# A change to a kernel

A Trainium2 kernel in raw Bass. Each change is traced through the code before it is run; then its result is given, and at the end why.

## The inputs

From the reference program:

~~~python
kernel_name = 'mk_adj_resnorm_d1_adj_r2_a13a8f'
_drawn_inputs = setup_inputs
def setup_inputs(seed: int=0):
    np.random.seed(seed)
    _w = jnp.asarray
    def _rec_inputs():
        import jax
        import jax.numpy as jnp
        _gk = jax.random.key(seed)
        x = -0.0001538 + 1 * jax.random.normal(jax.random.fold_in(_gk, 1), (128, 128, 384), jnp.float32)
        _a = jax.random.bernoulli(jax.random.fold_in(_gk, 2), 0.0625, (128, 128, 128))
        _a = jnp.logical_or(_a, jnp.swapaxes(_a, -1, -2))
        _a = jnp.logical_or(_a, jnp.eye(128, dtype=bool))
        _af = _a.astype(jnp.float32)
        _af = _af * jax.random.uniform(jax.random.fold_in(_gk, 3), (128, 128, 128), jnp.float32, 0.05, 4.42607)
        adj = _af
        return (x, adj)
    x, adj = _rec_inputs()
    def _L0_gnn_setup():
        import jax, jax.numpy as jnp
        import numpy as np
        NUM_HEADS = 12
        HIDDEN = 384
        HEAD = HIDDEN // NUM_HEADS
        SCALE = HIDDEN ** (-0.5)
        key = jax.random.key(seed)
        ks = jax.random.split(key, 8)
        B, N = (16, 256)
        std = HIDDEN ** (-0.5)
        return {'x': jax.random.normal(ks[0], (B, N, HIDDEN), dtype=jnp.float32), 'encoding_bias': jax.random.normal(ks[1], (B, N, N), dtype=jnp.float32), 'Wq': jax.random.normal(ks[2], (HIDDEN, HIDDEN), dtype=jnp.float32) * std, 'Wk': jax.random.normal(ks[3], (HIDDEN, HIDDEN), dtype=jnp.float32) * std, 'Wv': jax.random.normal(ks[4], (HIDDEN, HIDDEN), dtype=jnp.float32) * std, 'bv': jax.random.normal(ks[5], (HIDDEN,), dtype=jnp.float32) * 0.01, 'Wo': jax.random.normal(ks[6], (HIDDEN, HIDDEN), dtype=jnp.float32) * std, 'bo': jax.random.normal(ks[7], (HIDDEN,), dtype=jnp.float32) * 0.01}
    _L0_gnn_all = _L0_gnn_setup()
    _L0_gnn_in = {k: v for k, v in _L0_gnn_all.items() if k in ('Wq', 'Wk', 'Wv', 'bv', 'Wo', 'bo')}
    del _L0_gnn_all
    return {'x': x, 'adj': adj, 'L0_gnn_Wq': _L0_gnn_in['Wq'], 'L0_gnn_Wk': _L0_gnn_in['Wk'], 'L0_gnn_Wv': _L0_gnn_in['Wv'], 'L0_gnn_bv': _L0_gnn_in['bv'], 'L0_gnn_Wo': _L0_gnn_in['Wo'], 'L0_gnn_bo': _L0_gnn_in['bo']}
def setup_inputs(seed=0):
    import zlib
    import numpy as np
    out = dict(_drawn_inputs(seed))
    spreads = {}
    factors = {'L0_gnn_bv': 5.273, 'L0_gnn_bo': 5.82}
    for name, (base, spread) in spreads.items():
        noise = np.random.default_rng([zlib.crc32(name.encode()), seed]).standard_normal(out[name].shape)
        drawn = base * np.exp(spread * noise) if base else spread * noise
        out[name] = jnp.asarray(drawn.astype(out[name].dtype))
    for name, factor in factors.items():
        out[name] = (out[name] * factor).astype(out[name].dtype)
    return out
~~~

## The kernel

This version passes the check below. Parts that the changes do not touch are left out, as marked.

~~~python
import concourse.bass as bass
from concourse import mybir
from contextlib import ExitStack
BATCH, N, HIDDEN, HEADS = 128, 128, 384, 12
HEAD = HIDDEN // HEADS
P = 128
CHUNKS = HIDDEN // P
ROWS = P // HEAD
QUAD = 4
QUADS = BATCH // QUAD
TOK = QUAD * N
QK = 2 * CHUNKS
HALF = HEADS // 2
SCALE = float(HIDDEN) ** -0.5
EPS = 1e-5
# ... lines 16 to 22 stand in the diff
PAIR = 2 * N
PAIR_QUADS = (QUADS - 1,)
LAST = QUADS - 1
TAIL = BATCH - 10
def pair_blocks(n):
# ... lines 28 to 33 stand in the diff
    ACT = mybir.ActivationFunctionType
    ALU = mybir.AluOpType
    AX = mybir.AxisListType
    ctx = ExitStack()
    with ctx:
        def sb(name, shape, dt=f32):
            return ctx.enter_context(nc.sbuf_tensor(name, shape, dt))
        def bank(name):
            return ctx.enter_context(nc.psum_tensor(name, [P, 512], f32))
        def sem(name):
            return ctx.enter_context(nc.semaphore(name))
        x_sb = [sb(f"x_sb{p}", [P, QUAD, HIDDEN]) for p in range(2)]
        adj_sb = [sb(f"adj_sb{p}", [P, QUAD, N]) for p in range(2)]
        xT_raw = sb("xT_raw", [P, CHUNKS, TOK])
        xT_hi = [sb(f"xT_hi{p}", [P, CHUNKS, TOK], f32r) for p in range(2)]
        xT_lo = [sb(f"xT_lo{p}", [P, CHUNKS, TOK], f32r) for p in range(2)]
        qkT = [sb(f"qkT{p}", [P, QK, TOK]) for p in range(2)]
        v_sb = [sb(f"v_sb{p}", [P, QUAD, HIDDEN]) for p in range(2)]
        neg_a = [sb(f"neg_a{p}", [P, HEADS, N]) for p in range(2)]
        neg_max = [sb(f"neg_max{p}", [P, HEADS]) for p in range(2)]
        row_sum = [sb(f"row_sum{p}", [P, HEADS]) for p in range(2)]
        probs = [sb(f"probs{p}", [P, HEADS, N]) for p in range(2)]
        fold = sb("fold", [P, HEADS, N // 2])
        neg_sum = sb("neg_sum", [P, HEADS])
# ... lines 58 to 64 stand in the diff
        stats = sb("stats", [P, 6])
        mean_var = sb("mean_var", [P, 2])
        var_eps = sb("var_eps", [P, 1])
        minus_half = sb("minus_half", [P, 1])
        inv_std = sb("inv_std", [P, 1])
        out_sb = sb("out_sb", [P, QUAD, HIDDEN])
        w_raw = sb("w_raw", [P, CHUNKS, 4 * HIDDEN])
        w_hi = sb("w_hi", [P, CHUNKS, 4 * HIDDEN], f32r)
        w_lo = sb("w_lo", [P, CHUNKS, 4 * HIDDEN], f32r)
# ... lines 74 to 80 stand in the diff
        b_loaded = sem("b_loaded")
        xT_loaded = sem("xT_loaded")
        x_loaded = [sem(f"x_loaded{p}") for p in range(2)]
        adj_loaded = [sem(f"adj_loaded{p}") for p in range(2)]
        out_stored = [sem(f"out_stored{b}") for b in range(QUAD)]
        ident_steps = sem("ident_steps")
        w_hi_done = sem("w_hi_done")
        w_lo_done = sem("w_lo_done")
        xT_hi_done = sem("xT_hi_done")
        xT_lo_done = sem("xT_lo_done")
        qk_psum = sem("qk_psum")
        qk_done = sem("qk_done")
        v_psum = sem("v_psum")
        v_done = sem("v_done")
        scores_psum = sem("scores_psum")
        neg_a_done = sem("neg_a_done")
        exp_done = sem("exp_done")
        fold_done = sem("fold_done")
        mask_steps = sem("mask_steps")
        scale_done = sem("scale_done")
        probs_done = sem("probs_done")
        pT_psum = sem("pT_psum")
        pT_done = sem("pT_done")
        oT_psum = sem("oT_psum")
        oT_hi_done = sem("oT_hi_done")
        oT_lo_done = sem("oT_lo_done")
        y_psum = sem("y_psum")
        y_read = sem("y_read")
        ln_steps = sem("ln_steps")
        inv_std_done = sem("inv_std_done")
        out_done = sem("out_done")
        xb_done = sem("xb_done")
        block = ctx.enter_context(nc.Block())
        @block.sync
        def _(sp):
            for b in range(QUAD):
                sp.sem_inc(out_stored[b], 16)
            def load_x(q):
                sp.dma_start(x_sb[q % 2][:, :, :], x[bass.ds(QUAD * q, QUAD), :, :]
                             .rearrange("b n f -> n b f")).then_inc(x_loaded[q % 2], 16)
            def load_adj(q):
                sp.dma_start(adj_sb[q % 2][:, :, :], adj[bass.ds(QUAD * q, QUAD), :, :]
                             .rearrange("b n m -> n b m")).then_inc(adj_loaded[q % 2], 16)
            def load_xT(q):
                sp.dma_start(xT_raw[:, :, :], xT[bass.ds(q, 1), :, :, :]
                             .rearrange("q p c t -> p (q c) t")).then_inc(xT_loaded, 16)
            load_xT(0)
            for i, w in enumerate((wq_t, wk_t, wv_t, wo_t)):
                sp.dma_start(w_raw[:, :, i * HIDDEN:(i + 1) * HIDDEN],
                             w.rearrange("(c p) o -> p c o", p=P)).then_inc(w_loaded[i], 16)
            for vec, tile in ((bv, bv_sb), (bo, bo_sb)):
                sp.dma_start(tile[:, :], vec.rearrange("(a f) -> a f", a=1).broadcast_to([P, HIDDEN]))\
                  .then_inc(b_loaded, 16)
            load_adj(0)
            load_adj(1)
            sp.wait_ge(xT_lo_done, CHUNKS)
            load_xT(1)
            load_x(0)
            load_x(1)
            sp.wait_ge(xT_lo_done, 2 * CHUNKS)
# ... lines 141 to 147 stand in the diff
                    sp.dma_start(out[bass.ds(QUAD * q + b, 1), :, :].rearrange("b n f -> n (b f)"),
                                 out_sb[:, b, :]).then_inc(out_stored[b], 16)
                    if b == 1 and q + 2 < QUADS:
                        sp.wait_ge(neg_a_done, 16 * q + 16)
                        load_adj(q + 2)
                if q + 2 < QUADS:
                    load_x(q + 2)
            for b in range(QUAD):
                sp.wait_ge(out_stored[b], 16 * (QUADS + 1))
        @block.tensor
        def _(pe):
            def split_product(dst, stat_hi, stat_lo, mov_hi, mov_lo):
                for c in range(CHUNKS):
                    nc.tensor.matmul(dst, stat_hi(c), mov_hi(c), start=(c == 0), stop=False)
                    nc.tensor.matmul(dst, stat_hi(c), mov_lo(c), start=False, stop=False)
                    last = nc.tensor.matmul(dst, stat_lo(c), mov_hi(c), start=False, stop=(c == CHUNKS - 1))
                return last
            def project_qk(q, n, turn):
                p = q % 2
                if q not in PAIR_QUADS:
                    split_product(turn_bank[turn][:, :],
                                  lambda c: w_hi[:, c, n * P:(n + 1) * P], lambda c: w_lo[:, c, n * P:(n + 1) * P],
                                  lambda c: xT_hi[p][:, c, :], lambda c: xT_lo[p][:, c, :]).then_inc(qk_psum, 1)
                    return
                tok = pair_tokens(n)
                for i, k in enumerate(pair_blocks(n)):
                    last = split_product(turn_bank[turn][:, i * PAIR:(i + 1) * PAIR],
                                         lambda c: w_hi[:, c, k * P:(k + 1) * P],
                                         lambda c: w_lo[:, c, k * P:(k + 1) * P],
                                         lambda c: xT_hi[p][:, c, tok], lambda c: xT_lo[p][:, c, tok])
                last.then_inc(qk_psum, 1)
            def project_v(t, turn):
                p, tok = (t // QUAD) % 2, slice((t % QUAD) * N, (t % QUAD + 1) * N)
                split_product(turn_bank[turn][:, 0:HIDDEN],
                              lambda c: xT_hi[p][:, c, tok], lambda c: xT_lo[p][:, c, tok],
                              lambda c: w_hi[:, c, 2 * HIDDEN:3 * HIDDEN],
                              lambda c: w_lo[:, c, 2 * HIDDEN:3 * HIDDEN]).then_inc(v_psum, 1)
            def scores(t):
                p, tok = (t // QUAD) % 2, slice((t % QUAD) * N, (t % QUAD + 1) * N)
                if t > 0:
                    pe.wait_ge(neg_a_done, 4 * t)
# ... lines 189 to 195 stand in the diff
            def transpose_probs(t, pair):
                pe.wait_ge(probs_done, 2 * t + pair + 1)
                for r in range(2):
                    trio = 2 * pair + r
                    if pair == 1:
                        pe.wait_ge(pT_done, 4 * t + r + 1)
                    for c in range(CHUNKS):
                        last = nc.tensor.transpose(pT_bank[r][:, c * N:(c + 1) * N],
                                                   probs[t % 2][:, 3 * trio + c, :], ident[:, :])
                    last.then_inc(pT_psum, 1)
            def attend(t):
# ... lines 207 to 295 stand in the diff
                attend(t + 2)
# ... lines 297 to 356 stand in the diff
                project_out(t + 9)
            pe.wait_ge(ident_steps, 2)
            for _ in range(WARM_UP):
                nc.tensor.transpose(turn_bank[0][:, 0:P], ident[:, :], ident[:, :])
            pe.wait_ge(xT_lo_done, CHUNKS)
            for k in range(QK):
                if k <= CHUNKS:
                    pe.wait_ge(w_lo_done, k + 1)
                if k >= 2:
                    pe.wait_ge(qk_done, k - 1)
                project_qk(0, k, k % 2)
            pe.wait_ge(qk_done, QK)
            scores(0)
            pe.wait_ge(w_lo_done, len(W_PARTS))
            project_v(0, 0)
            project_v(1, 1)
            scores(1)
            pe.wait_ge(xT_lo_done, 2 * CHUNKS)
            pe.wait_ge(v_done, 2)
            project_qk(1, 0, 1)
            project_qk(1, 1, 0)
            pe.wait_ge(qk_done, QK + 1)
            project_qk(1, 2, 1)
            transpose_probs(0, 0)
            transpose_probs(0, 1)
            pe.wait_ge(qk_done, QK + 2)
            for q in range(LAST - 2):
                first_half(q)
                second_half(q)
            first_half(LAST - 2)
            last_graphs()
        @block.scalar
        def _(act):
            def keep_xT_hi(q, c):
                act.wait_ge(xT_loaded, 16 * q + 16)
                nc.scalar.activation(xT_hi[q % 2][:, c, :], xT_raw[:, c, :], ACT.Copy).then_inc(xT_hi_done, 1)
            def keep_w_hi(part):
                cols, factor = W_PARTS[part]
                act.wait_ge(w_loaded[cols.start // HIDDEN], 16)
                nc.scalar.activation(w_hi[:, :, cols], w_raw[:, :, cols], ACT.Copy, scale=factor)\
                    .then_inc(w_hi_done, 1)
            def keep_qk(q, n, turn):
                act.wait_ge(qk_psum, QK * q + n + 1)
                if q not in PAIR_QUADS:
                    nc.scalar.activation(qkT[q % 2][:, n, :], turn_bank[turn][:, :], ACT.Copy)\
                        .then_inc(qk_done, 1)
                    return
                blocks = pair_blocks(n)
                nc.scalar.activation(qkT[q % 2][:, blocks[0]:blocks[1] + 1, pair_tokens(n)],
                                     turn_bank[turn][:, :].rearrange("p (k n) -> p k n", k=2), ACT.Copy)\
                    .then_inc(qk_done, 1)
            def exp_trio(t, trio):
                act.wait_ge(neg_a_done, 4 * t + trio + 1)
                for u in range(CHUNKS * trio, CHUNKS * (trio + 1)):
                    last = nc.scalar.activation(probs[t % 2][:, u, :], neg_a[t % 2][:, u, :], ACT.Exp,
                                                bias=neg_max[t % 2][:, u:u + 1], scale=-1.0,
                                                accum_out=row_sum[t % 2][:, u:u + 1])
# ... lines 414 to 439 stand in the diff
                if more2:
# ... lines 441 to 449 stand in the diff
                    keep_qk(LAST, 4, turn)
                if more2:
                    exp_trio(t + 2, 2)
                if more:
                    keep_pT(t + 1, 2)
# ... lines 455 to 468 stand in the diff
                    keep_qk(LAST, 2, turn)
                if t == TAIL + 4:
                    keep_qk(LAST, 3, turn)
                if t == TAIL + 5:
                    keep_qk(LAST, 5, turn)
                if b == 1 and has_after:
                    keep_xT_hi(q + 2, 2)
            for c in range(CHUNKS):
                keep_xT_hi(0, c)
            for part in range(4):
                keep_w_hi(part)
            for k in range(QK):
                keep_qk(0, k, k % 2)
                if k < 2:
                    keep_w_hi(4 + k)
                if k >= CHUNKS:
                    keep_xT_hi(1, k - CHUNKS)
            for trio in range(4):
                exp_trio(0, trio)
            keep_qk(1, 0, 1)
            for trio in range(2):
                exp_trio(1, trio)
            keep_qk(1, 1, 0)
            keep_pT(0, 0)
            keep_pT(0, 1)
            keep_qk(1, 2, 1)
            keep_pT(0, 2)
            keep_pT(0, 3)
            for trio in range(2, 4):
                exp_trio(1, trio)
            for t in range(BATCH):
                graph(t)
        @block.vector
        def _(dve):
            def keep_xT_lo(q, c):
                dve.wait_ge(xT_hi_done, CHUNKS * q + c + 1)
                nc.vector.tensor_tensor(xT_lo[q % 2][:, c, :], xT_raw[:, c, :],
                                        xT_hi[q % 2][:, c, :].bitcast(f32), ALU.subtract).then_inc(xT_lo_done, 1)
            def keep_w_lo(part):
                dve.wait_ge(w_hi_done, part + 1)
                cols, factor = W_PARTS[part]
                nc.vector.scalar_tensor_tensor(out=w_lo[:, :, cols], in0=w_raw[:, :, cols],
                                               scalar=factor,
                                               in1=w_hi[:, :, cols].bitcast(f32), op0=ALU.mult,
                                               op1=ALU.subtract).then_inc(w_lo_done, 1)
            def keep_v(t, turn):
                dve.wait_ge(v_psum, t + 1)
                nc.vector.tensor_tensor(v_sb[(t // QUAD) % 2][:, t % QUAD, :], turn_bank[turn][:, 0:HIDDEN],
                                        bv_sb[:, :], ALU.add).then_inc(v_done, 1)
            def bias_trio(t, trio):
                q, b = t // QUAD, t % QUAD
                if b == 0 and trio == 0:
                    dve.wait_ge(adj_loaded[q % 2], 16 * (q // 2 + 1))
                dve.wait_ge(scores_psum, 4 * t + trio + 1)
# ... lines 523 to 529 stand in the diff
            def mask_sum(t, half):
                u = slice(HALF * half, HALF * (half + 1))
                dve.wait_ge(fold_done, 2 * t + half + 1)
                nc.vector.tensor_reduce(neg_sum[:, u], fold[:, u, :], AX.X, ALU.add).then_inc(mask_steps, 1)
            def mask_reciprocal(t, half):
                u = slice(HALF * half, HALF * (half + 1))
                dve.wait_ge(exp_done, 4 * t + 2 * half + 2)
                nc.vector.reciprocal(inv_sum[:, u], row_sum[t % 2][:, u]).then_inc(mask_steps, 1)
            def mask_live(t, half):
                u = slice(HALF * half, HALF * (half + 1))
                dve.wait_ge(mask_steps, MASK_STEPS * t + 3 * half + 1)
                nc.vector.tensor_tensor(live[:, u], neg_max[t % 2][:, u], neg_sum[:, u],
                                        ALU.logical_or).then_inc(mask_steps, 1)
            def mask_scale(t, half):
                u = slice(HALF * half, HALF * (half + 1))
                dve.wait_ge(mask_steps, MASK_STEPS * t + 3 * half + 3)
                nc.vector.tensor_tensor(row_scale[:, u], live[:, u], inv_sum[:, u], ALU.mult)\
                    .then_inc(scale_done, 1)
            def mask_half(t, half):
                for step in (mask_sum, mask_reciprocal, mask_live, mask_scale):
# ... lines 550 to 563 stand in the diff
                nc.vector.bn_stats(stats[:, :], y_sb[:, :]).then_inc(ln_steps, 1)
            def mean_variance(t):
                dve.wait_ge(ln_steps, LN_STEPS * t + 1)
                nc.vector.bn_aggr(mean_var[:, :], stats[:, :]).then_inc(ln_steps, 1)
            def add_eps(t):
                dve.wait_ge(ln_steps, LN_STEPS * t + 2)
                nc.vector.tensor_scalar(var_eps[:, :], mean_var[:, 1:2], EPS, None, ALU.add)\
                    .then_inc(ln_steps, 1)
            def normalise(t):
                dve.wait_ge(inv_std_done, t + 1)
                dve.wait_ge(out_stored[t % QUAD], 16 * (t // QUAD) + 16)
                nc.vector.tensor_scalar(out_sb[:, t % QUAD, :], y_sb[:, :], mean_var[:, 0:1], inv_std[:, 0:1],
# ... lines 576 to 592 stand in the diff
                    keep_xT_lo(q + 2, 2)
                if b % 2 == 0 and t <= TAIL:
                    keep_v(t + 2, turn)
                if TAIL + 2 <= t <= TAIL + 4:
                    keep_v(t + 2, turn)
                if TAIL + 6 <= t < BATCH - 1:
# ... lines 599 to 615 stand in the diff
            for part in range(len(W_PARTS)):
                keep_w_lo(part)
            for c in range(CHUNKS):
                keep_xT_lo(1, c)
            dve.wait_ge(b_loaded, 32)
            for trio in range(4):
                bias_trio(0, trio)
            keep_v(0, 0)
            keep_v(1, 1)
            mask_half(0, 0)
            for trio in range(4):
                bias_trio(1, trio)
            mask_half(0, 1)
            mask_half(1, 0)
            mask_half(1, 1)
            for t in range(BATCH):
                graph(t)
        @block.gpsimd
        def _(pool):
            def add_bo(t):
                q = t // QUAD
                if t % QUAD == 0:
                    pool.wait_ge(x_loaded[q % 2], 16 * (q // 2 + 1))
                nc.gpsimd.tensor_tensor(x_sb[q % 2][:, t % QUAD, :], x_sb[q % 2][:, t % QUAD, :], bo_sb[:, :],
                                        ALU.add).then_inc(xb_done, 1)
            def fold_half(t, half):
                u = slice(HALF * half, HALF * (half + 1))
                pool.wait_ge(neg_a_done, 4 * t + 2 * half + 2)
                nc.gpsimd.tensor_tensor(fold[:, u, :], neg_a[t % 2][:, u, 0:N // 2],
                                        neg_a[t % 2][:, u, N // 2:N], ALU.add).then_inc(fold_done, 1)
            def scale_half(t, half):
                u = slice(HALF * half, HALF * (half + 1))
                pool.wait_ge(scale_done, 2 * t + half + 1)
                nc.gpsimd.tensor_tensor(probs[t % 2][:, u, :], probs[t % 2][:, u, :],
                                        row_scale[:, u].unsqueeze(2).broadcast_to([P, HALF, N]),
                                        ALU.mult).then_inc(probs_done, 1)
            def inverse_std(t):
                pool.wait_ge(ln_steps, LN_STEPS * t + 3)
# ... lines 654 to 668 stand in the diff
                                    base=0, pattern=[[-1, P]], channel_multiplier=1).then_inc(ident_steps, 1)
            nc.gpsimd.memset(minus_half[:, :], -0.5).then_inc(ident_steps, 1)
            pool.wait_ge(ident_steps, 3)
            pool.wait_ge(b_loaded, 32)
            add_bo(0)
            for t in range(2):
                for half in range(2):
                    fold_half(t, half)
                for half in range(2):
                    scale_half(t, half)
            for t in range(BATCH):
                graph(t)
_OUT = "out_dram"
def kernel(x, adj, L0_gnn_Wq, L0_gnn_Wk, L0_gnn_Wv, L0_gnn_bv, L0_gnn_Wo, L0_gnn_bo):
    import numpy as np
    import concourse.bacc as bacc
    from concourse.bass_utils import run_bass_kernel_spmd
    x_quads = np.asarray(x).reshape(QUADS, QUAD, N, CHUNKS, P)
    arrays = {
        "x_dram": np.ascontiguousarray(x),
        "xT_dram": np.ascontiguousarray(x_quads.transpose(0, 4, 3, 1, 2)).reshape(QUADS, P, CHUNKS, TOK),
        "adj_dram": np.ascontiguousarray(adj),
        "wq_t_dram": np.ascontiguousarray(np.asarray(L0_gnn_Wq).T),
        "wk_t_dram": np.ascontiguousarray(np.asarray(L0_gnn_Wk).T),
        "wv_t_dram": np.ascontiguousarray(np.asarray(L0_gnn_Wv).T),
        "wo_t_dram": np.ascontiguousarray(np.asarray(L0_gnn_Wo).T),
        "bv_dram": np.ascontiguousarray(L0_gnn_bv), "bo_dram": np.ascontiguousarray(L0_gnn_bo),
    }
    nc = bacc.Bacc("TRN2", target_bir_lowering=False, num_devices=1)
    args = [nc.dram_tensor(name, a.shape, mybir.dt.from_np(a.dtype), kind="ExternalInput").ap()
            for name, a in arrays.items()]
    out = nc.dram_tensor(_OUT, (BATCH, N, HIDDEN), mybir.dt.float32, kind="ExternalOutput").ap()
# ... lines 701 to 703 left out
~~~

## The check

Each version is built for the chip and then run in the instruction-level simulator with its race detector on. The run must end, and the outputs must be finite and agree with the reference within bounds. A version can fail by a data race, a semaphore race, a deadlock, NaN or inf, wrong values, a read of memory that it has not written, or a refusal by the build. The simulator fills memory that was never written with NaN and refuses most reads of bytes that still belong to an earlier tile.

## Change 1, to the kernel above

~~~diff
--- before.py
+++ after.py
@@ -16,7 +16,7 @@
 WARM_UP = 30
 BIG = 3.0e38
 LN_STEPS = 3
-ATTEND_BANK = (0, 1, 1, 0)
+TAIL_BANK = (1, 0, 0, 1)
 W_PARTS = ([(slice(k * P, (k + 1) * P), SCALE) for k in range(CHUNKS)] +
            [(slice(i * HIDDEN, (i + 1) * HIDDEN), 1.0) for i in range(1, 4)])
 MASK_STEPS = 6
@@ -28,6 +28,10 @@
     return 2 * (n % CHUNKS), 2 * (n % CHUNKS) + 1
 def pair_tokens(n):
     return slice(PAIR * (n // CHUNKS), PAIR * (n // CHUNKS + 1))
+def home(t):
+    return 0 if t <= TAIL else TAIL_BANK[t % QUAD]
+def in_spare(t):
+    return t <= TAIL and t % 2 == 0
 def attention_kernel(nc, x, xT, adj, wq_t, wk_t, wv_t, wo_t, bv, bo, out):
     f32 = mybir.dt.float32
     f32r = mybir.dt.float32r
@@ -58,7 +62,7 @@
         live = sb("live", [P, HEADS])
         inv_sum = sb("inv_sum", [P, HEADS])
         row_scale = sb("row_scale", [P, HEADS])
-        pT = sb("pT", [P, HEADS, N])
+        pT = [sb(f"pT{p}", [P, HEADS, N]) for p in range(2)]
         oT_hi = sb("oT_hi", [P, CHUNKS, N], f32r)
         oT_lo = sb("oT_lo", [P, CHUNKS, N], f32r)
         y_sb = sb("y_sb", [P, HIDDEN])
@@ -74,7 +78,8 @@
         bv_sb = sb("bv_sb", [P, HIDDEN])
         bo_sb = sb("bo_sb", [P, HIDDEN])
         ident = sb("ident", [P, P])
-        score_bank = [bank(f"score_bank{i}") for i in range(ROWS)]
+        score_bank = ctx.enter_context(nc.psum_tensor("score_bank", [P, ROWS, 512], f32))
+        spare = score_bank[:, 0:CHUNKS, HIDDEN:512]
         pT_bank = [bank(f"pT_bank{i}") for i in range(2)]
         turn_bank = [bank(f"turn_bank{i}") for i in range(2)]
         w_loaded = [sem(f"w_loaded_{name}") for name in "qkvo"]
@@ -141,7 +146,7 @@
             load_xT(2)
             for q in range(QUADS):
                 for b in range(QUAD):
-                    if b == 3 and q + 3 < QUADS:
+                    if b == 2 and q + 3 < QUADS:
                         sp.wait_ge(xT_lo_done, CHUNKS * (q + 3))
                         load_xT(q + 3)
                     sp.wait_ge(out_done, QUAD * q + b + 1)
@@ -189,7 +194,7 @@
                 for c in range(CHUNKS):
                     for r in range(ROWS):
                         row = slice(HEAD * r, HEAD * (r + 1))
-                        last = nc.tensor.matmul(score_bank[r][:, c * N:(c + 1) * N], qkT[p][row, c, tok],
+                        last = nc.tensor.matmul(score_bank[:, r, c * N:(c + 1) * N], qkT[p][row, c, tok],
                                                 qkT[p][row, CHUNKS + c, tok], start=True, stop=True)
                         if c == CHUNKS - 1:
                             last.then_inc(scores_psum, 1)
@@ -207,89 +212,102 @@
                 p, b = (t // QUAD) % 2, t % QUAD
                 pe.wait_ge(v_done, t + 1)
                 pe.wait_ge(pT_done, 4 * t + 4)
+                if in_spare(t):
+                    pe.wait_ge(neg_a_done, 4 * (t + 2))
                 for c in range(CHUNKS):
                     for r in range(ROWS):
-                        h = ROWS * c + r
-                        last = nc.tensor.matmul(turn_bank[ATTEND_BANK[b]][HEAD * r:HEAD * (r + 1), c * N:(c + 1) * N],
-                                                v_sb[p][:, b, HEAD * h:HEAD * (h + 1)],
-                                                pT[:, CHUNKS * r + c, :], start=True, stop=True)
+                        h, part = ROWS * c + r, slice(HEAD * r, HEAD * (r + 1))
+                        if in_spare(t):
+                            dst = score_bank[part, c, HIDDEN:512]
+                        else:
+                            dst = turn_bank[home(t)][part, c * N:(c + 1) * N]
+                        last = nc.tensor.matmul(dst, v_sb[p][:, b, HEAD * h:HEAD * (h + 1)],
+                                                pT[t % 2][:, CHUNKS * r + c, :], start=True, stop=True)
                 last.then_inc(oT_psum, 1)
             def project_out(t):
                 pe.wait_ge(oT_lo_done, t + 1)
-                split_product(turn_bank[ATTEND_BANK[t % QUAD]][:, 0:HIDDEN],
+                split_product(turn_bank[home(t)][:, 0:HIDDEN],
                               lambda c: oT_hi[:, c, :], lambda c: oT_lo[:, c, :],
                               lambda c: w_hi[:, c, 3 * HIDDEN:4 * HIDDEN],
                               lambda c: w_lo[:, c, 3 * HIDDEN:4 * HIDDEN]).then_inc(y_psum, 1)
             def wait_y_read(t):
                 pe.wait_ge(y_read, t + 2)
             def first_half(q):
-                t, kn, ka = QUAD * q, QK * (q + 1), QK * (q + 2)
-                wait_y_read(t - 1)
+                t, kn = QUAD * q, QK * (q + 1)
+                if q > 0:
+                    wait_y_read(t - 2)
+                    attend(t - 1)
                 attend(t)
                 scores(t + 2)
                 transpose_probs(t + 1, 0)
                 pe.wait_ge(qk_done, kn + 3)
                 project_v(t + 2, 1)
-                project_out(t)
+                if q > 0:
+                    project_out(t - 1)
                 transpose_probs(t + 1, 1)
                 pe.wait_ge(v_done, t + 3)
                 project_v(t + 3, 1)
-                wait_y_read(t)
+                wait_y_read(t - 1)
                 project_qk(q + 1, 3, 0)
-                pe.wait_ge(v_done, t + 4)
-                attend(t + 1)
+                pe.wait_ge(oT_lo_done, t + 1)
                 scores(t + 3)
                 transpose_probs(t + 2, 0)
+                pe.wait_ge(v_done, t + 4)
+                project_qk(q + 1, 4, 1)
                 pe.wait_ge(qk_done, kn + 4)
-                project_qk(q + 1, 4, 0)
-                project_out(t + 1)
+                project_out(t)
                 transpose_probs(t + 2, 1)
                 pe.wait_ge(qk_done, kn + 5)
-                project_qk(q + 1, 5, 0)
+                project_qk(q + 1, 5, 1)
             def second_half(q):
                 t, kn, ka = QUAD * q, QK * (q + 1), QK * (q + 2)
-                wait_y_read(t + 1)
+                wait_y_read(t)
+                attend(t + 1)
                 attend(t + 2)
-                transpose_probs(t + 3, 0)
                 pe.wait_ge(qk_done, kn + 6)
                 scores(t + 4)
-                project_v(t + 4, 0)
-                project_out(t + 2)
+                transpose_probs(t + 3, 0)
+                project_v(t + 4, 1)
+                project_out(t + 1)
                 transpose_probs(t + 3, 1)
                 pe.wait_ge(v_done, t + 5)
-                project_v(t + 5, 0)
+                project_v(t + 5, 1)
                 pe.wait_ge(xT_lo_done, CHUNKS * (q + 3))
-                wait_y_read(t + 2)
-                project_qk(q + 2, 0, 1)
-                pe.wait_ge(v_done, t + 6)
-                attend(t + 3)
+                wait_y_read(t + 1)
+                project_qk(q + 2, 0, 0)
+                pe.wait_ge(oT_lo_done, t + 3)
                 scores(t + 5)
                 transpose_probs(t + 4, 0)
+                pe.wait_ge(v_done, t + 6)
+                project_qk(q + 2, 1, 1)
                 pe.wait_ge(qk_done, ka + 1)
-                project_qk(q + 2, 1, 1)
-                project_out(t + 3)
+                project_out(t + 2)
                 transpose_probs(t + 4, 1)
                 pe.wait_ge(qk_done, ka + 2)
                 project_qk(q + 2, 2, 1)
             def last_graphs():
                 t, k = TAIL, QK * LAST
-                wait_y_read(t - 1)
+                wait_y_read(t - 2)
+                attend(t - 1)
                 attend(t)
                 pe.wait_ge(qk_done, k)
                 scores(t + 2)
                 transpose_probs(t + 1, 0)
-                project_v(t + 2, 0)
-                project_out(t)
+                project_v(t + 2, 1)
+                project_out(t - 1)
                 transpose_probs(t + 1, 1)
                 pe.wait_ge(v_done, t + 3)
-                project_v(t + 3, 0)
+                project_v(t + 3, 1)
+                wait_y_read(t - 1)
+                project_out(t)
                 pe.wait_ge(v_done, t + 4)
                 attend(t + 1)
+                pe.wait_ge(oT_lo_done, t + 1)
                 scores(t + 3)
                 transpose_probs(t + 2, 0)
                 pe.wait_ge(xT_lo_done, CHUNKS * QUADS)
                 wait_y_read(t)
-                project_qk(LAST, 0, 1)
+                project_qk(LAST, 0, 0)
                 project_out(t + 1)
                 transpose_probs(t + 2, 1)
                 wait_y_read(t + 1)
@@ -297,60 +315,60 @@
                 scores(t + 4)
                 transpose_probs(t + 3, 0)
                 pe.wait_ge(qk_done, k + 1)
-                project_v(t + 4, 1)
+                project_v(t + 4, 0)
                 project_out(t + 2)
                 transpose_probs(t + 3, 1)
                 pe.wait_ge(v_done, t + 5)
-                project_qk(LAST, 1, 1)
+                project_qk(LAST, 1, 0)
                 pe.wait_ge(qk_done, k + 2)
                 attend(t + 3)
                 scores(t + 5)
                 transpose_probs(t + 4, 0)
                 wait_y_read(t + 2)
-                project_v(t + 5, 0)
+                project_v(t + 5, 1)
                 project_out(t + 3)
                 transpose_probs(t + 4, 1)
                 pe.wait_ge(v_done, t + 6)
-                project_qk(LAST, 2, 0)
+                project_qk(LAST, 2, 1)
                 wait_y_read(t + 3)
                 attend(t + 4)
                 pe.wait_ge(qk_done, k + 3)
                 scores(t + 6)
                 transpose_probs(t + 5, 0)
-                project_v(t + 6, 0)
+                project_v(t + 6, 1)
                 project_out(t + 4)
                 transpose_probs(t + 5, 1)
                 pe.wait_ge(v_done, t + 7)
-                project_qk(LAST, 3, 0)
+                project_qk(LAST, 3, 1)
                 pe.wait_ge(qk_done, k + 4)
                 attend(t + 5)
                 scores(t + 7)
                 transpose_probs(t + 6, 0)
                 wait_y_read(t + 4)
-                project_qk(LAST, 4, 1)
+                project_qk(LAST, 4, 0)
                 project_out(t + 5)
                 transpose_probs(t + 6, 1)
                 pe.wait_ge(qk_done, k + 5)
-                project_qk(LAST, 5, 1)
+                project_qk(LAST, 5, 0)
                 pe.wait_ge(qk_done, k + 6)
                 scores(t + 8)
                 wait_y_read(t + 5)
                 attend(t + 6)
                 transpose_probs(t + 7, 0)
-                project_v(t + 7, 1)
+                project_v(t + 7, 0)
                 project_out(t + 6)
                 transpose_probs(t + 7, 1)
                 scores(t + 9)
                 attend(t + 7)
                 transpose_probs(t + 8, 0)
                 wait_y_read(t + 6)
-                project_v(t + 8, 0)
+                project_v(t + 8, 1)
                 project_out(t + 7)
                 transpose_probs(t + 8, 1)
                 wait_y_read(t + 7)
                 attend(t + 8)
                 transpose_probs(t + 9, 0)
-                project_v(t + 9, 0)
+                project_v(t + 9, 1)
                 project_out(t + 8)
                 transpose_probs(t + 9, 1)
                 attend(t + 9)
@@ -414,26 +432,30 @@
                 last.then_inc(exp_done, 1)
             def keep_pT(t, trio):
                 act.wait_ge(pT_psum, 4 * t + trio + 1)
-                nc.scalar.activation(pT[:, CHUNKS * trio:CHUNKS * (trio + 1), :],
+                nc.scalar.activation(pT[t % 2][:, CHUNKS * trio:CHUNKS * (trio + 1), :],
                                      pT_bank[trio % 2][:, 0:HIDDEN].rearrange("p (c n) -> p c n", c=CHUNKS),
                                      ACT.Copy).then_inc(pT_done, 1)
             def keep_oT_hi(t):
                 act.wait_ge(oT_psum, t + 1)
-                nc.scalar.activation(oT_hi[:, :, :],
-                                     turn_bank[ATTEND_BANK[t % QUAD]][:, 0:HIDDEN]
-                                     .rearrange("p (c n) -> p c n", c=CHUNKS),
-                                     ACT.Copy).then_inc(oT_hi_done, 1)
+                act.wait_ge(y_psum, t)
+                if in_spare(t):
+                    act.wait_ge(neg_a_done, 4 * (t + 3))
+                src = spare if in_spare(t) else turn_bank[home(t)][:, 0:HIDDEN].rearrange("p (c n) -> p c n", c=CHUNKS)
+                nc.scalar.activation(oT_hi[:, :, :], src, ACT.Copy).then_inc(oT_hi_done, 1)
             def graph(t):
                 q, b = t // QUAD, t % QUAD
-                turn = 1 - ATTEND_BANK[b]
+                turn = 1 - home(t)
                 has_after = q + 2 < QUADS
                 more, more2 = t + 1 < BATCH, t + 2 < BATCH
                 tail = t >= TAIL
+                if t > TAIL:
+                    keep_oT_hi(t)
+                elif t > 0 and t % 2 == 0:
+                    keep_oT_hi(t - 1)
                 if b == 1 and not tail:
-                    keep_qk(q + 1, 3, turn)
+                    keep_qk(q + 1, 3, 0)
                 if b == 3 and not tail:
-                    keep_qk(q + 2, 0, turn)
-                keep_oT_hi(t)
+                    keep_qk(q + 2, 0, 0)
                 if more:
                     keep_pT(t + 1, 0)
                     keep_pT(t + 1, 1)
@@ -441,9 +463,9 @@
                     exp_trio(t + 2, 0)
                     exp_trio(t + 2, 1)
                 if b == 1 and not tail:
-                    keep_qk(q + 1, 4, turn)
+                    keep_qk(q + 1, 4, 1)
                 if b == 3 and not tail:
-                    keep_qk(q + 2, 1, turn)
+                    keep_qk(q + 2, 1, 1)
                 if t == TAIL + 1:
                     keep_qk(LAST, 0, turn)
                 if t == TAIL + 5:
@@ -455,14 +477,16 @@
                     keep_pT(t + 1, 3)
                 if more2:
                     exp_trio(t + 2, 3)
+                if in_spare(t):
+                    keep_oT_hi(t)
                 if b == 0 and has_after:
                     act.wait_ge(v_psum, t + 4)
                     keep_xT_hi(q + 2, 0)
                     keep_xT_hi(q + 2, 1)
                 if b == 1 and not tail:
-                    keep_qk(q + 1, 5, turn)
+                    keep_qk(q + 1, 5, 1)
                 if b == 3 and not tail:
-                    keep_qk(q + 2, 2, turn)
+                    keep_qk(q + 2, 2, 1)
                 if t == TAIL + 2:
                     keep_qk(LAST, 1, turn)
                 if t == TAIL + 3:
@@ -523,7 +547,7 @@
                 for c in range(CHUNKS):
                     u = CHUNKS * trio + c
                     last = nc.vector.tensor_tensor_reduce(
-                        out=neg_a[t % 2][:, u, :], in0=score_bank[trio][:, c * N:(c + 1) * N],
+                        out=neg_a[t % 2][:, u, :], in0=score_bank[:, trio, c * N:(c + 1) * N],
                         in1=adj_sb[q % 2][:, b, :], scale=-1.0, scalar=BIG, op0=ALU.add, op1=ALU.min,
                         accum_out=neg_max[t % 2][:, u:u + 1])
                 last.then_inc(neg_a_done, 1)
@@ -550,14 +574,13 @@
                     step(t, half)
             def keep_oT_lo(t):
                 dve.wait_ge(oT_hi_done, t + 1)
-                nc.vector.tensor_tensor(oT_lo[:, :, :],
-                                        turn_bank[ATTEND_BANK[t % QUAD]][:, 0:HIDDEN]
-                                        .rearrange("p (c n) -> p c n", c=CHUNKS),
-                                        oT_hi[:, :, :].bitcast(f32), ALU.subtract).then_inc(oT_lo_done, 1)
+                src = spare if in_spare(t) else turn_bank[home(t)][:, 0:HIDDEN].rearrange("p (c n) -> p c n", c=CHUNKS)
+                nc.vector.tensor_tensor(oT_lo[:, :, :], src, oT_hi[:, :, :].bitcast(f32), ALU.subtract)\
+                    .then_inc(oT_lo_done, 1)
             def residual(t):
                 dve.wait_ge(xb_done, t + 1)
                 dve.wait_ge(y_psum, t + 1)
-                nc.vector.tensor_tensor(y_sb[:, :], turn_bank[ATTEND_BANK[t % QUAD]][:, 0:HIDDEN],
+                nc.vector.tensor_tensor(y_sb[:, :], turn_bank[home(t)][:, 0:HIDDEN],
                                         x_sb[(t // QUAD) % 2][:, t % QUAD, :], ALU.add).then_inc(y_read, 1)
             def statistics(t):
                 dve.wait_ge(y_read, t + 2)
@@ -576,17 +599,18 @@
                                         ALU.subtract, ALU.mult).then_inc(out_done, 1)
             def graph(t):
                 q, b = t // QUAD, t % QUAD
-                turn = 1 - ATTEND_BANK[b]
+                turn = 1 - home(t)
                 has_after = q + 2 < QUADS
                 more2 = t + 2 < BATCH
                 bias_first = TAIL + 6 <= t < BATCH - 2
-                if not bias_first:
-                    keep_oT_lo(t)
+                g = t if t > TAIL else t - 1
+                if g >= 0 and not in_spare(g) and not bias_first:
+                    keep_oT_lo(g)
                 if more2:
                     for trio in range(4):
                         bias_trio(t + 2, trio)
                 if bias_first:
-                    keep_oT_lo(t)
+                    keep_oT_lo(g)
                 if b == 1 and has_after:
                     keep_xT_lo(q + 2, 0)
                 if b == 2 and has_after:
@@ -599,17 +623,27 @@
                     keep_v(t + 1, turn)
                 if more2:
                     mask_half(t + 2, 0)
-                residual(t)
-                statistics(t)
-                mean_variance(t)
-                add_eps(t)
+                if g >= 0:
+                    residual(g)
+                    statistics(g)
+                    mean_variance(g)
+                    add_eps(g)
                 if b == 1 and has_after:
                     keep_xT_lo(q + 2, 1)
                 if b % 2 == 0 and t <= TAIL:
                     keep_v(t + 3, turn)
-                normalise(t)
+                if g >= 0:
+                    normalise(g)
+                if in_spare(t):
+                    keep_oT_lo(t)
                 if more2:
                     mask_half(t + 2, 1)
+                if t == TAIL:
+                    residual(t)
+                    statistics(t)
+                    mean_variance(t)
+                    add_eps(t)
+                    normalise(t)
             dve.sem_inc(y_read, 1)
             for c in range(CHUNKS):
                 keep_xT_lo(0, c)
@@ -654,15 +688,20 @@
                 nc.gpsimd.tensor_tensor(inv_std[:, :], var_eps[:, :], minus_half[:, :], ALU.pow)\
                     .then_inc(inv_std_done, 1)
             def graph(t):
+                g = t if t > TAIL else t - 1
                 if t + 2 < BATCH:
                     fold_half(t + 2, 0)
                     fold_half(t + 2, 1)
                     scale_half(t + 2, 0)
-                inverse_std(t)
-                if t + 1 < BATCH:
-                    add_bo(t + 1)
+                if g >= 0:
+                    inverse_std(g)
+                    if g + 1 < BATCH:
+                        add_bo(g + 1)
                 if t + 2 < BATCH:
                     scale_half(t + 2, 1)
+                if t == TAIL:
+                    inverse_std(t)
+                    add_bo(t + 1)
             nc.gpsimd.memset(ident[:, :], 0.0).then_inc(ident_steps, 1)
             pool.wait_ge(ident_steps, 1)
             nc.gpsimd.affine_select(out=ident[:, :], in_=ident[:, :], compare_op=ALU.not_equal, fill=1.0,
~~~

### Trace

1. Hunks in order.
- `ATTEND_BANK` becomes `TAIL_BANK`; `home(t)` gives bank 0 up to TAIL=118; `in_spare(t)` picks even t ≤ 118.
- `pT` becomes two buffers.
- Four score banks become one tensor [P,4,512]; `spare` is columns 384:512 of its banks 0-2.
- `load_xT(q+3)` moves from b==3 to b==2.
- PE: `scores`, `attend`, `project_out`, both halves and the tail are re-banked; odd attends run one half later.
- ACT: `keep_pT`, `keep_oT_hi`, `graph` order and bank arguments.
- DVE: bias source, `keep_oT_lo`, `residual`, a lag of one graph (`g = t - 1`).
- Pool: the same lag, with a catch-up at t == TAIL.

2. Space and operands. PSUM is 4+2+2 = 8 banks, as before. SBUF tensors sum to about 193964 bytes per partition with the second `pT` (6144 more); the Trainium skill gives about 208 KiB usable, roughly 212992 bytes, so it fits. Each attend matmul writes 32 partitions by 128 columns inside one bank. `spare` is [P,3,128], read by ACT, and by DVE with an SBUF second input: one PSUM operand. Legal.

3. Does `scores(t+2)` damage the spare columns? Its matmuls have `start=True`, which by the Trainium skill's PSUM page clears bits over the bank, not data. Every attend matmul is itself start-and-stop, so nothing later accumulates on cleared bits. Data survives.

4. Can engines meet in a score bank? Take t=4. `attend(4)` waits neg_a_done 24, so DVE has read scores 0..5. `scores(6)` follows on PE. ACT's `keep_oT_hi(4)` waits neg_a_done 28, after DVE's read of scores 6. DVE's `keep_oT_lo(4)` waits oT_hi_done 5. PE's `scores(7)` sits behind `pe.wait_ge(oT_lo_done, t + 1)` = 5. For t+2=6, `attend(6)` waits 32 and `scores(9)` waits oT_lo_done 7. All accesses are serialised.

5. `transpose_probs(t + 2, 0)` used to follow `attend(t+1)`, which waited pT_done 4(t+1)+4; that wait has moved away. Are both pT banks free? Nearest remaining wait: oT_lo_done t+1. It comes from DVE after ACT's `keep_oT_hi(t)`, which ACT issues after `keep_pT(t+1,2)` and `(t+1,3)`. The Trainium skill calls ACT strict FIFO, and the three-activation `exp_trio` counts only its last instruction on the same basis. In the second half, oT_lo_done t+3 covers `keep_pT(t+3,3)` likewise. The removed wait is replaced transitively.

6. `pT[t%2]` reuse: `keep_pT(t+1)` overwrites what `attend(t-1)` read. For even t, ACT first runs `keep_oT_hi(t-1)`, waiting oT_psum t. For odd t, graph(t-1) ended its spare work with `keep_oT_hi(t-1)`, the same count. For t=0 nothing has read it. The single `oT_hi`/`oT_lo` are guarded by `act.wait_ge(y_psum, t)`: project_out(t-1) is done.

7. Bank 0, steady: y(t-1) read (y_read t+1), qk3, kn+4, y(t), y_read t+2, attend(t+1), oT_lo, y(t+1), y_read t+3, qk0, ka+1, y(t+2), then y_read(t+2) before the next odd attend. Bank 1: v(t+2), v_done t+3, v(t+3), v_done t+4, qk4, kn+5, qk5, kn+6, v(t+4), v_done t+5, v(t+5), v_done t+6, qk1, ka+2, qk2, then the next kn+3. ACT's explicit 0,1,1 matches. Initially, `wait_y_read(-1)` needs 1, supplied by `dve.sem_inc`.

8. Deadlock at q=0: DVE graph(0) has g=-1, so no residual; it reaches `keep_oT_lo(0)`. ACT gets there after keep_pT(1,3) and exp(2,3), with y_psum 0 and neg_a_done 12. PE has already issued attend(0), scores(2), both transposes and v(2), v(3). Graph(1) then supplies residual(0), which needs y_psum 1: PE issues project_out(0) after qk3, which ACT drains at the start of graph(1). No cycle.

9. Middle trip q=1, t=4: DVE graph(4) begins with oT_lo(3). PE's attend(3) waits y_read 4, given by residual(2) in graph(3). ACT needs y_psum 3, from the previous half. Then project_out(3) lets residual(3) run before keep_v(7)'s completion is needed. Pool graph(4) runs inverse_std(3) and add_bo(4); residual(4) in graph(5) needs xb_done 5. Ordered.

10. SP: at b==2 it waits xT_lo_done 3(q+3), given in DVE graph(4q+2); the preceding out_done 4q+2 is also in that graph. Neither depends on the new load. The old `xT_raw` contents are consumed by then. `load_x(q+2)` still follows the last normalise of quad q.

11. TAIL: DVE graph(118) does residual(117), oT_lo(118), mask_half(120,1), residual(118). PE waits y_read 119, then project_out(118) on bank 0. Pool graph(118) adds inverse_std(118) and add_bo(119) after scale_half(120,1). No crossing.

12. Tail banks: home for 119..127 is 1,1,0,0,1,1,0,0,1, turn the opposite. PE's qk turns 0,0,1,1,0,0 match ACT at t=119,120,121,122,123,123. PE's v(122..127) turns 0,1,1,0,1,1 match DVE at t=120,121,122,124,125,126. attend(119) on bank 1 follows v_done 122; qk0 on bank 0 follows y_read 120.

13. Weighing: no buffer, bank or wait count is left open. The riskiest new access is the pT-bank overwrite of step 5, closed by `pe.wait_ge(oT_lo_done, t + 1)` through ACT order. The forecast is that the version passes.

Verdict before the run: it passes the check (chance of passing: 85 in 100).

### Result

The version passed the check.

## Why change 1 passed

A near version failed with a data race:

~~~text
PsumBankConflict: PSUM bank conflict (core 0): Activation READ(score_bank) and the earlier PE WRITE(score_bank) both use PSUM bank 0, partitions 0-31, and nothing orders them: the earlier instruction is PE instruction #233 and engine Activation is only synchronized with PE instructions through #219.
Prior Instruction I-745 :  PE Matmult out=[dt.float32@score_bank_set+128:[[2048, 128], [1, 128]]] in=[dt.float32@qkT0_set+2432:[[3072, 32], [1, 128]], dt.float32@qkT0_set+896:[[3072, 32], [1, 128]]] start_tensor_calc=True stop_tensor_calc=True tile_size=(32, 128) tile_position=(0, 0) 
[cut]
~~~

From that version to this one (the hunks that bear on the fault; 4 others are left out):

~~~diff
--- before.py
+++ after.py
@@ -213,4 +213,6 @@
                 pe.wait_ge(v_done, t + 1)
                 pe.wait_ge(pT_done, 4 * t + 4)
+                if in_spare(t):
+                    pe.wait_ge(neg_a_done, 4 * (t + 2))
                 for c in range(CHUNKS):
                     for r in range(ROWS):
@@ -248,4 +250,5 @@
                 wait_y_read(t - 1)
                 project_qk(q + 1, 3, 0)
+                pe.wait_ge(oT_lo_done, t + 1)
                 scores(t + 3)
                 transpose_probs(t + 2, 0)
@@ -273,4 +276,5 @@
                 wait_y_read(t + 1)
                 project_qk(q + 2, 0, 0)
+                pe.wait_ge(oT_lo_done, t + 3)
                 scores(t + 5)
                 transpose_probs(t + 4, 0)
@@ -299,4 +303,5 @@
                 pe.wait_ge(v_done, t + 4)
                 attend(t + 1)
+                pe.wait_ge(oT_lo_done, t + 1)
                 scores(t + 3)
                 transpose_probs(t + 2, 0)
@@ -434,4 +439,6 @@
                 act.wait_ge(oT_psum, t + 1)
                 act.wait_ge(y_psum, t)
+                if in_spare(t):
+                    act.wait_ge(neg_a_done, 4 * (t + 3))
                 src = spare if in_spare(t) else turn_bank[home(t)][:, 0:HIDDEN].rearrange("p (c n) -> p c n", c=CHUNKS)
                 nc.scalar.activation(oT_hi[:, :, :], src, ACT.Copy).then_inc(oT_hi_done, 1)
~~~

The easiest place to break is the use of columns 384:512 of score banks 0 to 2 for even graphs, because those banks also take the scores that PE writes. The columns are disjoint. Even so, the Trainium skill's PSUM page lets no two engines touch one bank and quadrant at once, whatever the address, and the checker applies this as `PsumBankConflict`.

The near version let ACT read `score_bank` against a PE write in bank 0, partitions 0-31. The named matmul writes columns 128:256, and its inputs 896 (512+384) and 2432 (2048+384) in `qkT0` fit `scores` of the last graph of a quad, c=1, r=0. The likely pair is `scores(3)` against `keep_oT_hi(0)`; the message names no graph.

Here `pe.wait_ge(oT_lo_done, t + 1)` stands before `scores(t + 3)`, so PE writes the next scores only after ACT and then DVE have read the spare columns. `oT_lo_done, t + 3` does the same for `scores(t + 5)`. The other side is closed by `act.wait_ge(neg_a_done, 4 * (t + 3))`, which holds ACT until DVE has drained `scores(t + 2)`, and `pe.wait_ge(neg_a_done, 4 * (t + 2))` holds the attend write until DVE has drained `scores(t + 1)`.

The trace in hindsight. The forecast was right. Step 4 decided it: for t=4 the waits are neg_a_done 24, then 28, oT_hi_done 5 and oT_lo_done 5, and for t=6 they are 32 and 7, as the code gives. It closes the kind of pairing that the near version's message reports, an ACT read of the spare columns against a PE write of later scores. Step 13 named the pT bank of step 5 as the riskiest access, while the near version broke at the spare columns, which step 4 had already covered. The pass settles, in the simulator only, the start-up waits of step 8 and the tail turns of step 12; a chip was not run.

To carry over. When a result is parked in unused columns of a PSUM bank that another engine keeps writing, check for waits on both sides of every read by bank and quadrant, not by column: the write before the read, the next write after it, and any other engine's read of that bank and quadrant.
